# A change to a kernel

A Trainium2 kernel in raw Bass. Each change is traced through the code before it is run; then its result is given, and at the end why.

## The inputs

From the reference program:

~~~python
kernel_name = 'mk_recurrent_d1_jaxref_r8_bba3f3'
~~~

The reference program's inputs, by name, type and shape:

~~~text
L0_attn_x: float32 [8, 256, 256]
L0_attn_g_norm: float32 [256]
L0_attn_Wq: float32 [256, 2048]
L0_attn_Wkv: float32 [256, 256]
L0_attn_Wout: float32 [2048, 256]
L0_attn_g_out: float32 [256]
L0_ffn_Wr: float32 [64, 256]
L0_ffn_router_bias: float32 [64]
L0_ffn_affinity: float32 [64, 4]
L0_ffn_te_W1: float32 [128, 256]
L0_ffn_te_b1: float32 [128]
L0_ffn_te_W2: float32 [4, 128]
L0_ffn_te_b2: float32 [4]
L0_ffn_Wg: float32 [64, 256, 64]
L0_ffn_Wu: float32 [64, 256, 64]
L0_ffn_Wd: float32 [64, 64, 256]
L0_ffn_Sg: float32 [2, 256, 256]
L0_ffn_Su: float32 [2, 256, 256]
L0_ffn_Sd: float32 [2, 256, 256]
~~~

## The kernel

This version passes the check below. Parts that the changes do not touch are left out, as marked.

~~~python
from contextlib import ExitStack
import concourse.bass as bass
from concourse import mybir
F32 = mybir.dt.float32
F32R = mybir.dt.float32r
U32 = mybir.dt.uint32
I32 = mybir.dt.int32
BF16 = mybir.dt.bfloat16
ALU = mybir.AluOpType
ACT = mybir.ActivationFunctionType
AX_X = mybir.AxisListType.X
P = 128
EPS = 1e-5
L2_EPS = 1e-12
SCALE = 16.0
TOPK = 4
def build(nc, x, wq, wkv, wout, g_norm, g_out, wr_t, r_bias, aff_t, w1_t, b1, w2_t, b2, w_expert, w_shared, ident_in, tri_in, iota_in, out):
    B, N, D = x.shape
    HID = wq.shape[1]
    DH = P
    HEADS = HID // DH
    E = wr_t.shape[1]
    ND = w2_t.shape[1]
    F = P // 2
# ... lines 25 to 27 left out
    TOK = B * N
    TT = N // P
    KC = D // P
    TILES = TOK // P
    HP = HEADS // 2
    PAIR = 2 * N
    GT = 4
    NG = TILES // GT
    NB = TOK * TOPK // P + E
    SLOTS = NB * P
    DUOS = NB // 2
    assert TT == 2 and KC == 2 and HP == 8 and PAIR == 512
    x_rows = x.rearrange("b (t p) d -> p (b t) d", p=P)
    out_rows = out.rearrange("b (t p) d -> p (b t) d", p=P)
    slot_x = nc.dram_tensor("slot_x", (SLOTS, D), F32, kind="Internal").ap()
    slot_y = nc.dram_tensor("slot_y", (SLOTS, D), F32, kind="Internal").ap()
    block_expert = nc.dram_tensor("block_expert", (NB, 1), U32, kind="Internal").ap()
    with ExitStack() as whole:
        def sem(name):
            return whole.enter_context(nc.semaphore(name))
        def sbuf(ctx, name, shape, dt=F32):
            return ctx.enter_context(nc.sbuf_tensor(name, shape, dt))
        def psum(ctx, name, shape, dt=F32):
            return ctx.enter_context(nc.psum_tensor(name, shape, dt))
        def bcast(a, shape):
            return a.to_broadcast(shape)
        x_sb = sbuf(whole, "x_sb", [P, TILES, D])
        xn_t = sbuf(whole, "xn_t", [P, KC, TOK])
        attn_out = sbuf(whole, "attn_out", [P, TILES, D])
        ident = sbuf(whole, "ident", [P, P])
        slots = sbuf(whole, "slots", [P, TILES, TOPK], U32)
        gates = sbuf(whole, "gates", [P, TILES, TOPK])
        minus_half = sbuf(whole, "minus_half", [P, 8])
        spare = sbuf(whole, "spare", [P, 8])
        attention = ExitStack()
        xa_t = sbuf(attention, "xa_t", [P, KC, TOK])
        wq_hi = sbuf(attention, "wq_hi", [P, KC, HID], F32R)
        wq_lo = sbuf(attention, "wq_lo", [P, KC, HID], F32R)
        wkv_hi = sbuf(attention, "wkv_hi", [P, KC, 2 * DH], F32R)
        wkv_lo = sbuf(attention, "wkv_lo", [P, KC, 2 * DH], F32R)
        wo_hi = sbuf(attention, "wo_hi", [P, HEADS, D], F32R)
        wo_lo = sbuf(attention, "wo_lo", [P, HEADS, D], F32R)
        g_out_b = sbuf(attention, "g_out_b", [P, D])
# ... lines 71 to 79 stand in the diff
        b1_sb = sbuf(prep, "b1_sb", [P, 1])
        w2_sb = sbuf(prep, "w2_sb", [P, ND])
        b2_b = sbuf(prep, "b2_b", [P, ND])
# ... lines 83 to 92 stand in the diff
        task = sbuf(prep, "task", [P, B, ND])
        task_s = sbuf(prep, "task_s", [P, B])
        dom = sbuf(prep, "dom", [P, B, E])
        dom_part = sbuf(prep, "dom_part", [P, B, E])
        choice = sbuf(prep, "choice", [P, TILES, E])
# ... lines 98 to 104 stand in the diff
        tri_b = sbuf(prep, "tri_b", [P, P], BF16)
        ones_b = sbuf(prep, "ones_b", [P, P], BF16)
        count_i = sbuf(prep, "count_i", [P, E], I32)
        blocks_i = sbuf(prep, "blocks_i", [P, E], I32)
        blocks = sbuf(prep, "blocks", [P, E])
        ends = [sbuf(prep, f"ends{k}", [P, E]) for k in range(2)]
        slot_f = sbuf(prep, "slot_f", [P, TILES, TOPK])
        picked = sbuf(prep, "picked", [P, TILES, TOPK])
        row = sbuf(prep, "row", [P, 3, TILES])
        block_no = sbuf(prep, "block_no", [P, 1])
        owner = sbuf(prep, "owner", [P, 1])
        owner_i = sbuf(prep, "owner_i", [P, 1], U32)
# ... lines 117 to 130 stand in the diff
        wkv_loaded = sem("wkv_loaded")
        wo_loaded = sem("wo_loaded")
        half_set = sem("half_set")
        ln_step = sem("ln_step")
        var_ready = sem("var_ready")
        rstd_ready = sem("rstd_ready")
# ... lines 137 to 146 stand in the diff
        h1_ready = sem("h1_ready")
# ... lines 148 to 167 stand in the diff
                for b in range(B):
                    sp.dma_start(x_sb[:, b * TT:(b + 1) * TT, :], x_rows[:, b * TT:(b + 1) * TT, :]).then_inc(x_loaded, 16)
                sp.dma_start(wq_raw, wq.rearrange("(c p) n -> p c n", p=P)).then_inc(wq_loaded, 16)
# ... lines 171 to 176 stand in the diff
                sp.dma_start(block_expert, owner_i[:, :]).then_inc(owner_stored, 16)
                sp.wait_ge(owner_stored, 16)
                sp.wait_ge(slots_cleared, 16 * (SLOTS // (8 * P)))
            @block.scalar
            def _(act):
                def row_b(a, n):
                    return a.unsqueeze(0).to_broadcast([P, n])
                act.dma_start(ident[:, :], ident_in).then_inc(const_loaded, 16)
                act.dma_start(g_col[:, :], g_norm).then_inc(const_loaded, 16)
                act.dma_start(wr_sb[:, :, :], wr_t.rearrange("(c p) e -> p c e", p=P)).then_inc(const_loaded, 16)
                act.dma_start(w1_sb[:, :, :], w1_t.rearrange("(c p) e -> p c e", p=P)).then_inc(const_loaded, 16)
                act.dma_start(b1_sb[:, :], b1).then_inc(const_loaded, 16)
                act.dma_start(w2_sb[:, :], w2_t).then_inc(const_loaded, 16)
                act.dma_start(b2_b[:, :], row_b(b2, ND)).then_inc(const_loaded, 16)
                act.dma_start(rbias_b[:, :], row_b(r_bias, E)).then_inc(const_loaded, 16)
                act.dma_start(iota_b[:, :], row_b(iota_in[0:E], E)).then_inc(const_loaded, 16)
                act.dma_start(g_out_b[:, :], row_b(g_out, D)).then_inc(const_loaded, 16)
# ... lines 194 to 328 stand in the diff
                then(nc.vector.tensor_reduce(task_s[:, :], task[:, :, :], AX_X, ALU.add))
                then(nc.vector.reciprocal(task_s[:, :], task_s[:, :]))
                then(nc.vector.scalar_tensor_tensor(task[:, :, :], task[:, :, :], 0.5, bcast(task_s[:, :].unsqueeze(2), [P, B, ND]), ALU.mult, ALU.mult))
                for a in range(ND):
                    dst = dom if a == 0 else dom_part
                    then(nc.vector.tensor_tensor(dst[:, :, :], bcast(task[:, :, a].unsqueeze(2), [P, B, E]),
# ... lines 335 to 377 stand in the diff
                a, step = 0, 1
                while step < E:
                    nc.vector.tensor_copy(ends[1 - a][:, 0:step], ends[a][:, 0:step])
                    then(nc.vector.tensor_tensor(ends[1 - a][:, step:E], ends[a][:, step:E], ends[a][:, 0:E - step], ALU.add))
                    a, step = 1 - a, 2 * step
                last_end = ends[a]
                then(nc.vector.tensor_scalar(ends[1 - a][:, :], last_end[:, :], block_no[:, 0:1], None, ALU.is_le))
# ... lines 385 to 396 stand in the diff
        work = ExitStack()
        xs_hi = sbuf(work, "xs_hi", [P, KC, N], F32R)
        xs_lo = sbuf(work, "xs_lo", [P, KC, N], F32R)
        kv_rows = sbuf(work, "kv_rows", [P, TT, 2 * DH])
        k_sq = sbuf(work, "k_sq", [P, TT, DH])
        k_norm = sbuf(work, "k_norm", [P, TT, DH])
        kt_hi = sbuf(work, "kt_hi", [P, N], F32R)
        kt_lo = sbuf(work, "kt_lo", [P, N], F32R)
        v_hi = sbuf(work, "v_hi", [P, TT, DH], F32R)
        v_lo = sbuf(work, "v_lo", [P, TT, DH], F32R)
        QT = 2 * TT
        pick_f = sbuf(work, "pick_f", [P, QT, QT])
        pick_row = sbuf(work, "pick_row", [P, QT, QT], F32R)
        q_sq = sbuf(work, "q_sq", [P, 4, DH])
        q_sum = sbuf(work, "q_sum", [P, 4])
        q_var = sbuf(work, "q_var", [P, 4])
        q_scale = sbuf(work, "q_scale", [P, 4])
        k_sum = sbuf(work, "k_sum", [P, 2])
        k_var = sbuf(work, "k_var", [P, 2])
        k_scale = sbuf(work, "k_scale", [P, 2])
        q_norm = sbuf(work, "q_norm", [P, TT, 2, DH])
        qt_hi = sbuf(work, "qt_hi", [P, 2, PAIR], F32R)
        qt_lo = sbuf(work, "qt_lo", [P, 2, PAIR], F32R)
        w_f = sbuf(work, "w_f", [P, TT, PAIR])
        w_hi = sbuf(work, "w_hi", [P, 2, TT, PAIR], F32R)
        w_lo = sbuf(work, "w_lo", [P, 2, TT, PAIR], F32R)
# ... lines 423 to 430 left out
        row_stage = sbuf(work, "row_stage", [P, 2, D])
        slot_stage = sbuf(work, "slot_stage", [P, 2, TOPK], U32)
        work_ps = ExitStack()
        ps_q = psum(work_ps, "ps_q", [P, TT, 2, DH])
        ps_t = psum(work_ps, "ps_t", [P, PAIR])
        ps_s = psum(work_ps, "ps_s", [P, TT, PAIR])
        ps_av = psum(work_ps, "ps_av", [P, PAIR])
        ps_sum = psum(work_ps, "ps_sum", [P, 512])
        ps_acc = psum(work_ps, "ps_acc", [P, 2, TT, D])
# ... lines 440 to 507 left out
        with nc.Block() as block:
            @block.tensor
            def _(pe):
# ... lines 511 to 514 left out
                def step(b, hp):
# ... lines 516 to 593 left out
                    if live(b, hp, 3):
                        pe.wait_ge(sums_copied, u - 2)
                        nc.tensor.transpose(sum_turned, w_sums[:, :], ident[:, :]).then_inc(sums_turned, 1)
# ... lines 597 to 612 left out
            def _(act):
                def step(b, hp):
                    u = HP * b + hp
                    if hp == 0 and started(b):
# ... lines 617 to 619 left out
                        nc.scalar.activation(xs_hi[:, :, :], xa_t[:, :, cols], ACT.Copy).then_inc(xs_hi_ready, 1)
# ... lines 621 to 626 left out
                    if hp == 1 and started(b):
                        act.wait_ge(k_turned, b + 1)
                        nc.scalar.activation(kt_hi[:, :], ps_t[:, 0:N], ACT.Copy).then_inc(kt_hi_ready, 1)
                    if live(b, hp, 2):
# ... lines 631 to 633 left out
                        nc.scalar.activation(w_hi[:, hp % 2, :, :], w_f[:, :, :], ACT.Copy).then_inc(w_hi_ready, 1)
                    if live(b, hp, 3):
# ... lines 636 to 638 left out
                        nc.scalar.activation(ot_hi[:, (hp + 1) % 2, :], ps_av[:, :], ACT.Copy).then_inc(ot_hi_ready, 1)
                    if hp == 2 and started(b):
                        if not first(b):
                            act.wait_ge(av_done, HP * b)
                        nc.scalar.activation(v_hi[:, :, :], kv_rows[:, :, DH:2 * DH], ACT.Copy).then_inc(v_hi_ready, 1)
                    if live(b, hp, 3):
# ... lines 645 to 647 left out
                        nc.scalar.activation(w_sums[0:QT, :], sum_rows, ACT.Copy).then_inc(sums_copied, 1)
                    if live(b, hp, 1):
# ... lines 650 to 652 left out
                        nc.scalar.activation(qt_hi[:, (hp + 1) % 2, :], ps_t[:, :], ACT.Copy).then_inc(qt_hi_ready, 1)
                    if hp == 0 and started(b):
# ... lines 655 to 658 left out
                        nc.scalar.activation(kv_rows[:, :, :], ps_acc[:, 0, :, :], ACT.Copy).then_inc(kv_copied, 1)
# ... lines 660 to 668 left out
            def _(dve):
# ... lines 670 to 677 left out
                def batch_rows(b, t, count):
                    at = b * TT + t
                    return attn_out[:, at:at + count, :] if isinstance(at, int) else attn_out[:, bass.ds(at, count), :]
                def step(b, hp):
                    u = HP * b + hp
                    if hp == 0 and started(b):
                        dve.wait_ge(xs_hi_ready, b + 1)
                        cols = slice(b * N, (b + 1) * N) if isinstance(b, int) else bass.ds(b * N, N)
                        nc.vector.tensor_tensor(xs_lo[:, :, :], xa_t[:, :, cols], xs_hi[:, :, :].bitcast(F32), ALU.subtract).then_inc(xs_ready, 1)
# ... lines 687 to 693 left out
                    if hp == 5 and not first(b):
# ... lines 695 to 701 left out
                        nc.vector.tensor_tensor(rows, rows, bcast(g_out_b[:, :].unsqueeze(1), [P, TT, D]), ALU.mult).then_inc(out_normed, 1)
                    if hp == 1 and started(b):
                        dve.wait_ge(kt_hi_ready, b + 1)
                        nc.vector.tensor_tensor(kt_lo[:, :], ps_t[:, 0:N], kt_hi[:, :].bitcast(F32), ALU.subtract).then_inc(kt_lo_ready, 1)
                    if live(b, hp, 2):
                        dve.wait_ge(w_hi_ready, u - 1)
                        i = hp % 2
                        nc.vector.tensor_tensor(w_lo[:, i, :, :], w_f[:, :, :], w_hi[:, i, :, :].bitcast(F32), ALU.subtract).then_inc(w_lo_ready, 1)
                    if live(b, hp, 3):
                        i = (hp + 1) % 2
                        dve.wait_ge(ot_hi_ready, u - 2)
                        nc.vector.tensor_tensor(ot_lo[:, i, :], ps_av[:, :], ot_hi[:, i, :].bitcast(F32), ALU.subtract).then_inc(ot_lo_ready, 1)
                    if live(b, hp, 1):
                        i = (hp + 1) % 2
                        dve.wait_ge(qt_hi_ready, u)
                        nc.vector.tensor_tensor(qt_lo[:, i, :], ps_t[:, :], qt_hi[:, i, :].bitcast(F32), ALU.subtract).then_inc(qt_lo_ready, 1)
                    if hp == 0 and started(b):
                        dve.wait_ge(ksq_ready, b + 1)
                        nc.vector.tensor_reduce(k_sum[:, :], k_sq[:, :, :], AX_X, ALU.add).then_inc(k_link, 1)
                        dve.wait_ge(k_link, b + 1)
                        nc.vector.tensor_scalar(k_var[:, :], k_sum[:, :], 1.0 / SCALE, L2_EPS / SCALE, ALU.mult, ALU.add).then_inc(ksum_ready, 1)
                    if started(b):
                        dve.wait_ge(qsq_ready, u + 1)
                        nc.vector.tensor_reduce(q_sum[:, :], q_sq[:, :, :], AX_X, ALU.add).then_inc(q_link, 1)
# ... lines 726 to 738 left out
                    if live(b, hp, 4):
# ... lines 740 to 744 left out
                        for h in range(2):
                            for t in range(TT):
                                rows = batch_rows(of, t, 1).rearrange("p t d -> p (t d)")
                                scale = w_rec[:, hp % 2, h * TT + t:h * TT + t + 1]
# ... lines 749 to 781 left out
            def _(pool):
                def step(b, hp):
                    u = HP * b + hp
                    if hp == 0 and started(b):
                        pool.wait_ge(ksum_ready, b + 1)
                        nc.gpsimd.tensor_tensor(k_scale[:, :], k_var[:, :], minus_half[:, 0:2], ALU.pow).then_inc(kscale_ready, 1)
                    if hp == 2 and started(b):
                        pool.wait_ge(v_hi_ready, b + 1)
                        nc.gpsimd.tensor_tensor(v_lo[:, :, :], kv_rows[:, :, DH:2 * DH], v_hi[:, :, :].bitcast(F32), ALU.subtract).then_inc(v_ready, 1)
                    if started(b):
                        i, k = hp // SEND, hp % SEND
                        pool.wait_ge(rows_staged, 2 * b + i + 1)
                        pool.wait_ge(qsum_ready, u + 1)
                        nc.gpsimd.tensor_tensor(q_scale[:, :], q_var[:, :], minus_half[:, 0:4], ALU.pow).then_inc(qscale_ready, 1)
                        nc.gpsimd.indirect_dma_start(slot_x, bass.IndirectOffsetOnAxis(slot_stage[:, i, k:k + 1], 0), row_stage[:, i, :], None).then_inc(rows_sent[i], 16)
                    if hp == 4 and not first(b):
                        pool.wait_ge(ovar_ready, b)
                        nc.gpsimd.tensor_tensor(o_rstd[:, :], o_var[:, :], minus_half[:, 0:TT], ALU.pow).then_inc(orstd_ready, 1)
# ... lines 800 to 879 left out
        with nc.Block() as block:
            @block.sync
            def _(sp):
# ... lines 883 to 887 left out
                def step(d, i, j):
                    if on(d, 4):
                        sp.wait_ge(xe_turned, d - 3)
                    src = slots_of[d] if isinstance(d, int) else slots_of[bass.ds(d, 1)].rearrange("j p k d -> p (j k) d")
                    sp.dma_start(x_in[:, i, :, :], src).then_inc(xe_loaded[i], 16)
                    if on(d, 4):
                        sp.wait_ge(we_lo_ready, d - 3)
                    for k in range(2):
                        at = owners[0:1, 2 * d + k:2 * d + k + 1] if isinstance(d, int) else owners[0:1, bass.ds(2 * d + k, 1)]
                        e = sp.value_load(at, min_val=0, max_val=E - 1)
                        sp.dma_start(we_raw[:, i, k, :], w_expert[bass.ds(e, 1)].rearrange("e p n -> p (e n)")).then_inc(we_loaded[i], 16)
# ... lines 899 to 901 left out
            def _(pe):
# ... lines 903 to 938 left out
                def step(d, i, j):
# ... lines 940 to 949 left out
                    if on(d, 3):
# ... lines 951 to 955 left out
                        for k in range(2):
                            cols = slice(k * P, (k + 1) * P)
                            dst = ps_y[1 - n][:, k, :]
# ... lines 959 to 961 left out
                    if on(d, 1):
# ... lines 963 to 970 left out
                        for k in range(2):
                            cols = slice(k * P, (k + 1) * P)
                            dst = ps_gu[1 - n][:, cols]
# ... lines 974 to 983 left out
            def _(act):
# ... lines 985 to 993 left out
                def step(d, i, j):
                    n = i % 2
                    early = isinstance(j, int) and j == 0
                    if i == 0 and on(d, 0):
                        if not early:
                            act.wait_ge(su_done, j)
                        cols = slice(j * P, (j + 1) * P) if isinstance(j, int) else bass.ds(j * P, P)
                        nc.scalar.activation(xh[:, :, :], xn_t[:, :, cols], ACT.Copy).then_inc(xh_ready, 1)
                    if i == 1 and on(d, 0):
                        act.wait_ge(sg_done, j + 1)
                        if not early:
                            act.wait_ge(shid_ready, j)
                        nc.scalar.activation(gate_s[:, :], ps_sg[:, :], ACT.Silu).then_inc(sgate_ready, 1)
                    if i == 3 and on(d, 0):
                        act.wait_ge(shid_turned, j + 1)
                        if not early:
                            act.wait_ge(sy_done, j)
                        nc.scalar.activation(hs_hi[:, :, :].rearrange("p h t -> p (h t)"), ps_sg[:, :], ACT.Copy).then_inc(hs_hi_ready, 1)
                    if on(d, 2):
                        act.wait_ge(gu_done, d - 1)
                        if on(d, 4):
                            act.wait_ge(hid_ready, d - 3)
                        nc.scalar.activation(gate_e[F:P, n, :], ps_gu[n][0:F, 0:2 * P], ACT.Silu).then_inc(gate_ready, 1)
                    if on(d, 0):
                        act.wait_ge(xe_turned, d + 1)
                        nc.scalar.activation(xe_hi[:, n, :, :], ps_x[n][:, :, :], ACT.Copy).then_inc(xe_hi_ready, 1)
                    if on(d, 2):
                        act.wait_ge(hid_ready, d - 1)
                        if on(d, 4):
                            act.wait_ge(y_done, d - 3)
                        nc.scalar.activation(he[0:F, n, :], hid_e[:, n, :], ACT.Copy).then_inc(he_hi_ready, 1)
                    if on(d, -1):
                        split_weights(d + 1, (i + 1) % WBUF, j + (i + 1) // WBUF)
                    if on(d, 4):
                        act.wait_ge(y_copied, d - 3)
                        dst = slot_y.rearrange("(j k p) d -> j p k d", k=2, p=P)
                        dst = dst[d - 4] if isinstance(d, int) else dst[bass.ds(d - 4, 1)].rearrange("j p k d -> p (j k) d")
                        act.dma_start(dst, y_out[:, i, :, :]).then_inc(y_stored[i], 16)
# ... lines 1032 to 1035 left out
            def _(pool):
                def step(d, i, j):
                    pool.wait_ge(we_hi_ready, d + 1)
                    nc.gpsimd.tensor_tensor(we_lo[:, i, :, :], we_raw[:, i, :, :], we_hi[:, i, :, :].bitcast(F32), ALU.subtract).then_inc(we_lo_ready, 1)
                duos(pool, step, 0)
            @block.vector
            def _(dve):
                dve.wait_ge(sh_hi_ready, 1)
                nc.vector.tensor_tensor(sh_lo[:, :], sh_raw[:, :], sh_hi[:, :].bitcast(F32), ALU.subtract).then_inc(sh_lo_ready, 1)
                def step(d, i, j):
# ... lines 1046 to 1108 left out
        with nc.Block() as block:
# ... lines 1110 to 1136 left out
            def _(dve):
# ... lines 1138 to 1144 left out
                def body(g, i, first_g, last_g):
# ... lines 1146 to 1151 left out
                    for k in range(TOPK):
                        base = shared_y[:, tile_of(g, i), :].rearrange("p t d -> p (t d)") if k == 0 else total[:, i, :]
                        ins = nc.vector.scalar_tensor_tensor(total[:, i, :], picks[:, i, k, :], gate_now[:, i, k:k + 1], base, ALU.mult, ALU.add)
# ... lines 1155 to 1167 left out
def kernel(L0_attn_x, L0_attn_g_norm, L0_attn_Wq, L0_attn_Wkv, L0_attn_Wout, L0_attn_g_out, L0_ffn_Wr,
# ... lines 1169 to 1174 left out
    E, D, F = L0_ffn_Wg.shape
# ... lines 1176 to 1201 left out
~~~

## The check

Each version is built for the chip and then run in the instruction-level simulator with its race detector on. The run must end, and the outputs must be finite and agree with the reference within bounds. A version can fail by a data race, a semaphore race, a deadlock, NaN or inf, wrong values, a read of memory that it has not written, or a refusal by the build. The simulator fills memory that was never written with NaN and refuses most reads of bytes that still belong to an earlier tile.

## Change 1, to the kernel above

~~~diff
--- before.py
+++ after.py
@@ -71,9 +71,7 @@
         prep = ExitStack()
         wo_raw = sbuf(prep, "wo_raw", [P, HEADS, D])
         wkv_raw = sbuf(prep, "wkv_raw", [P, KC, 2 * DH])
-        xn = sbuf(prep, "xn", [P, TT, D])
-        xa = sbuf(prep, "xa", [P, TT, D])
-        xn_stat = sbuf(prep, "xn_stat", [P, KC, N])
+        xn_stat = sbuf(prep, "xn_stat", [P, 2, KC, N])
         g_col = sbuf(prep, "g_col", [P, KC])
         wr_sb = sbuf(prep, "wr_sb", [P, KC, E])
         w1_sb = sbuf(prep, "w1_sb", [P, KC, P])
@@ -83,10 +81,11 @@
         aff_b = sbuf(prep, "aff_b", [P, ND, E])
         rbias_b = sbuf(prep, "rbias_b", [P, E])
         iota_b = sbuf(prep, "iota_b", [P, E])
-        stats = sbuf(prep, "stats", [P, TT, 6])
-        meanvar = sbuf(prep, "meanvar", [P, TT, 2])
-        var_eps = sbuf(prep, "var_eps", [P, TT])
-        rstd = sbuf(prep, "rstd", [P, TT])
+        stats = sbuf(prep, "stats", [P, TILES, 6])
+        meanvar = sbuf(prep, "meanvar", [P, TILES, 2])
+        var_eps = sbuf(prep, "var_eps", [P, TILES])
+        rstd = sbuf(prep, "rstd", [P, TILES])
+        half_row = sbuf(prep, "half_row", [P, TILES])
         x_sum = sbuf(prep, "x_sum", [P, KC, B])
         raw_logits = sbuf(prep, "raw_logits", [P, TILES, E])
         h1_rep = sbuf(prep, "h1_rep", [P, B, P])
@@ -98,7 +97,8 @@
         top = sbuf(prep, "top", [P, TILES, 8])
         top_at = sbuf(prep, "top_at", [P, TILES, 8], U32)
         top_f = sbuf(prep, "top_f", [P, TILES, 8])
-        part = [sbuf(prep, f"part{k}", [P, TILES, E]) for k in range(2)]
+        parts = sbuf(prep, "parts", [P, TOPK, TILES, E])
+        part = [parts[:, k, :, :] for k in range(TOPK)]
         mask_b = sbuf(prep, "mask_b", [P, TILES, E], BF16)
         before_b = sbuf(prep, "before_b", [P, TILES + 1, E], BF16)
         tri_sb = sbuf(prep, "tri_sb", [P, P])
@@ -117,14 +117,16 @@
         zeros = sbuf(prep, "zeros", [P, D])
         wq_raw = attn_out[:, :, :].rearrange("p t d -> p (t d)").rearrange("p (c n) -> p c n", c=KC)
         hit = [attn_out[:, 4 * k:4 * k + 4, :].rearrange("p a (t e) -> p (a t) e", e=E) for k in range(TOPK)]
+        xa_rows = parts[:, :, :, :].rearrange("p k t e -> p (k t e)").rearrange("p (t d) -> p t d", d=D)
+        assert TOPK * E == D
         prep_ps = ExitStack()
-        ps_xn = psum(prep_ps, "ps_xn", [P, KC, N])
-        ps_xa = psum(prep_ps, "ps_xa", [P, KC, N])
-        ps_logits = psum(prep_ps, "ps_logits", [P, TT, E])
-        ps_h1 = psum(prep_ps, "ps_h1", [P, B])
-        ps_task = psum(prep_ps, "ps_task", [P, B, ND])
+        ps_xn = [psum(prep_ps, f"ps_xn{i}", [P, KC, N]) for i in range(2)]
+        ps_logits = [psum(prep_ps, f"ps_logits{i}", [P, TT, E]) for i in range(2)]
+        ps_small = psum(prep_ps, "ps_small", [P, 512])
+        ps_h1 = ps_small[:, 0:B]
+        ps_task = ps_small[:, B:B + B * ND].rearrange("p (b a) -> p b a", a=ND)
+        ps_count = ps_small[:, P:P + E]
         ps_rank = psum(prep_ps, "ps_rank", [P, TILES, E])
-        ps_count = psum(prep_ps, "ps_count", [P, E])
         x_loaded = sem("x_loaded")
         const_loaded = sem("const_loaded")
         wq_loaded = sem("wq_loaded")
@@ -137,10 +139,11 @@
         xn_ready = sem("xn_ready")
         xa_ready = sem("xa_ready")
         xn_turned = sem("xn_turned")
+        xn_copied = sem("xn_copied")
+        xn_kept = sem("xn_kept")
         xa_turned = sem("xa_turned")
-        xn_copied = sem("xn_copied")
-        xn_summed = sem("xn_summed")
-        xa_copied = sem("xa_copied")
+        xa_kept = sem("xa_kept")
+        x_summed = sem("x_summed")
         logits_done = sem("logits_done")
         logits_copied = sem("logits_copied")
         h1_done = sem("h1_done")
@@ -148,20 +151,40 @@
         task_done = sem("task_done")
         task_max = sem("task_max")
         task_exp = sem("task_exp")
+        row_max = sem("row_max")
         choice_sub = sem("choice_sub")
         choice_exp = sem("choice_exp")
         zeros_set = sem("zeros_set")
         slots_cleared = sem("slots_cleared")
-        row_kept = sem("row_kept")
         tri_ready = sem("tri_ready")
+        hits_ready = sem("hits_ready")
         mask_ready = sem("mask_ready")
         ranked = sem("ranked")
+        score_parts = sem("score_parts")
+        scores_summed = sem("scores_summed")
+        places_ready = sem("places_ready")
+        place_parts = sem("place_parts")
         owner_ready = sem("owner_ready")
         owner_stored = sem("owner_stored")
         hi_split = sem("hi_split")
         lo_split = sem("lo_split")
-        LN_LINKS = 8
         CONSTS = 13
+        def batches(eng, step, late):
+            for b in range(4):
+                step(b, b % 2)
+            if eng is nc.tensor:
+                for b in range(4, B):
+                    step(b, b % 2)
+            else:
+                with eng.Fori(2, B // 2) as j:
+                    for i in range(2):
+                        step(2 * j + i, i)
+            for i in range(late):
+                step(B + i, i % 2)
+        def has(b, lag):
+            return not isinstance(b, int) or 0 <= b - lag < B
+        def of_batch(b, n):
+            return slice(b * n, (b + 1) * n) if isinstance(b, int) else bass.ds(b * n, n)
         with nc.Block() as block:
             @block.sync
             def _(sp):
@@ -171,6 +194,7 @@
                 sp.dma_start(wkv_raw[:, :, :], wkv.rearrange("(c p) n -> p c n", p=P)).then_inc(wkv_loaded, 16)
                 sp.dma_start(wo_raw[:, :, :], wout.rearrange("(h p) n -> p h n", p=P)).then_inc(wo_loaded, 16)
                 sp.wait_ge(zeros_set, 1)
+                sp.wait_ge(const_loaded, 16 * CONSTS)
                 for a in range(SLOTS // (8 * P)):
                     sp.dma_start(slot_x.rearrange("(a p r) d -> a p r d", p=P, r=8)[a], bcast(zeros[:, :].unsqueeze(1), [P, 8, D])).then_inc(slots_cleared, 16)
                 sp.wait_ge(owner_ready, 1)
@@ -194,135 +218,146 @@
                 act.dma_start(aff_b[:, :, :].rearrange("p a e -> p (a e)"), row_b(aff_t.rearrange("a e -> (a e)"), ND * E)).then_inc(const_loaded, 16)
                 act.dma_start(tri_sb[:, :], tri_in).then_inc(const_loaded, 16)
                 act.dma_start(block_no[:, :], iota_in.unsqueeze(1)).then_inc(const_loaded, 16)
-                act.wait_ge(const_loaded, 16 * CONSTS)
-                nc.scalar.activation(tri_b[:, :], tri_sb[:, :], ACT.Copy).then_inc(tri_ready, 1)
-                with act.Fori(0, B) as b:
-                    act.wait_ge(xn_ready, b + 1)
-                    nc.scalar.activation(x_sb[:, bass.ds(b * TT, TT), :], xn[:, :, :], ACT.Copy).then_inc(row_kept, 1)
-                    act.wait_ge(xn_turned, b + 1)
-                    nc.scalar.activation(xn_t[:, :, bass.ds(b * N, N)], ps_xn[:, :, :], ACT.Copy)
-                    act.wait_ge(logits_done, b + 1)
-                    act.wait_ge(xn_summed, b + 1)
-                    nc.scalar.activation(xn_stat[:, :, :], ps_xn[:, :, :], ACT.Copy).then_inc(xn_copied, 1)
-                    act.wait_ge(xa_turned, b + 1)
-                    for c in range(KC):
-                        last = nc.scalar.activation(xa_t[:, c, bass.ds(b * N, N)], ps_xa[:, c, :], ACT.Copy, scale=g_col[:, c:c + 1])
-                    last.then_inc(xa_copied, 1)
-                    act.wait_ge(logits_done, b + 2)
-                    nc.scalar.activation(raw_logits[:, bass.ds(b * TT, TT), :], ps_logits[:, :, :], ACT.Copy).then_inc(logits_copied, 1)
-                act.wait_ge(h1_done, 1)
-                nc.scalar.activation(h1_rep[:, :, :], bcast(ps_h1[:, :].unsqueeze(2), [P, B, P]), ACT.Gelu,
-                                     bias=b1_sb[:, 0:1], scale=1.0 / N).then_inc(h1_ready, 1)
                 act.wait_ge(wq_loaded, 16)
                 nc.scalar.activation(wq_hi[:, :, :], wq_raw, ACT.Copy).then_inc(hi_split, 1)
                 act.wait_ge(wkv_loaded, 16)
                 nc.scalar.activation(wkv_hi[:, :, :], wkv_raw[:, :, :], ACT.Copy).then_inc(hi_split, 1)
+                act.wait_ge(const_loaded, 16 * CONSTS)
+                nc.scalar.activation(tri_b[:, :], tri_sb[:, :], ACT.Copy).then_inc(tri_ready, 1)
+                def step(b, i):
+                    if has(b, 0):
+                        act.wait_ge(xn_turned, b + 1)
+                        if has(b, 2):
+                            act.wait_ge(logits_done, b - 1)
+                        nc.scalar.activation(xn_stat[:, i, :, :], ps_xn[i][:, :, :], ACT.Copy).then_inc(xn_copied, 1)
+                        nc.scalar.activation(xn_t[:, :, of_batch(b, N)], ps_xn[i][:, :, :], ACT.Copy).then_inc(xn_kept, 1)
+                    if has(b, 1):
+                        act.wait_ge(logits_done, b)
+                        nc.scalar.activation(raw_logits[:, of_batch(b - 1, TT), :], ps_logits[1 - i][:, :, :], ACT.Copy).then_inc(logits_copied, 1)
+                batches(act, step, 1)
+                act.wait_ge(h1_done, 1)
+                nc.scalar.activation(h1_rep[:, :, :], bcast(ps_h1.unsqueeze(2), [P, B, P]), ACT.Gelu,
+                                     bias=b1_sb[:, 0:1], scale=1.0 / N).then_inc(h1_ready, 1)
                 act.wait_ge(wo_loaded, 16)
                 nc.scalar.activation(wo_hi[:, :, :], wo_raw[:, :, :], ACT.Copy).then_inc(hi_split, 1)
                 act.wait_ge(task_max, 1)
                 nc.scalar.activation(task[:, :, :], task[:, :, :], ACT.Exp).then_inc(task_exp, 1)
+                def turn_step(b, i):
+                    act.wait_ge(xa_turned, b + 1)
+                    for c in range(KC):
+                        last = nc.scalar.activation(xa_t[:, c, of_batch(b, N)], ps_xn[i][:, c, :], ACT.Copy, scale=g_col[:, c:c + 1])
+                    last.then_inc(xa_kept, 1)
+                batches(act, turn_step, 0)
                 act.wait_ge(choice_sub, 1)
                 nc.scalar.activation(raw_logits[:, :, :], raw_logits[:, :, :], ACT.Exp).then_inc(choice_exp, 1)
             @block.gpsimd
             def _(pool):
+                nc.gpsimd.memset(half_row[:, :], -0.5).then_inc(half_set, 1)
                 nc.gpsimd.memset(minus_half[:, :], -0.5).then_inc(half_set, 1)
                 nc.gpsimd.memset(zeros[:, :], 0.0).then_inc(zeros_set, 1)
-                pool.wait_ge(half_set, 1)
-                with pool.Fori(0, B) as b:
-                    for k in range(2):
-                        pool.wait_ge(var_ready, 2 * b + k + 1)
-                        nc.gpsimd.tensor_tensor(rstd[:, :], var_eps[:, :], minus_half[:, 0:TT], ALU.pow).then_inc(rstd_ready, 1)
+                pool.wait_ge(half_set, 2)
+                pool.wait_ge(var_ready, 1)
+                nc.gpsimd.tensor_tensor(rstd[:, :], var_eps[:, :], half_row[:, :], ALU.pow).then_inc(rstd_ready, 1)
+                pool.wait_ge(hi_split, 2)
+                nc.gpsimd.tensor_tensor(wkv_lo[:, :, :], wkv_raw[:, :, :], wkv_hi[:, :, :].bitcast(F32), ALU.subtract).then_inc(lo_split, 1)
+                nc.gpsimd.tensor_tensor(wq_lo[:, 0, :], wq_raw[:, 0, :], wq_hi[:, 0, :].bitcast(F32), ALU.subtract).then_inc(lo_split, 1)
+                pool.wait_ge(var_ready, 2)
+                nc.gpsimd.tensor_tensor(rstd[:, :], var_eps[:, :], half_row[:, :], ALU.pow).then_inc(rstd_ready, 1)
+                nc.gpsimd.tensor_tensor(wq_lo[:, 1, :], wq_raw[:, 1, :], wq_hi[:, 1, :].bitcast(F32), ALU.subtract).then_inc(lo_split, 1)
+                pool.wait_ge(row_max, 1)
+                nc.gpsimd.tensor_tensor(raw_logits[:, :, :], raw_logits[:, :, :], bcast(row[:, 0, :].unsqueeze(2), [P, TILES, E]), ALU.subtract).then_inc(choice_sub, 1)
                 pool.wait_ge(hi_split, 3)
                 nc.gpsimd.tensor_tensor(wo_lo[:, :, :], wo_raw[:, :, :], wo_hi[:, :, :].bitcast(F32), ALU.subtract).then_inc(lo_split, 1)
+                pool.wait_ge(hits_ready, 1)
+                pool.wait_ge(mask_ready, 1)
+                pool.wait_ge(choice_exp, 1)
+                for k in range(TOPK):
+                    nc.gpsimd.tensor_tensor(part[k], hit[k], raw_logits[:, :, :], ALU.mult).then_inc(score_parts, 1)
+                pool.wait_ge(places_ready, 1)
+                pool.wait_ge(scores_summed, 1)
+                nc.gpsimd.tensor_tensor(part[3], hit[3], choice[:, :, :], ALU.mult).then_inc(place_parts, 1)
             @block.tensor
             def _(pe):
+                def step(b, i):
+                    if has(b, 0):
+                        pe.wait_ge(xn_ready, b + 1)
+                        if has(b, 2):
+                            pe.wait_ge(xn_kept, b - 1)
+                        for c in range(KC):
+                            for t in range(TT):
+                                at = b * TT + t
+                                src = x_sb[:, at, c * P:(c + 1) * P]
+                                last = nc.tensor.transpose(ps_xn[i][:, c, t * P:(t + 1) * P], src, ident[:, :])
+                        last.then_inc(xn_turned, 1)
+                    if has(b, 1):
+                        pe.wait_ge(xn_copied, b)
+                        if has(b, 3):
+                            pe.wait_ge(logits_copied, b - 2)
+                        for t in range(TT):
+                            for c in range(KC):
+                                last = nc.tensor.matmul(ps_logits[1 - i][:, t, :], xn_stat[:, 1 - i, c, t * P:(t + 1) * P], wr_sb[:, c, :],
+                                                        start=(c == 0), stop=(c == KC - 1))
+                        last.then_inc(logits_done, 1)
                 pe.wait_ge(const_loaded, 16 * CONSTS)
-                with pe.Fori(0, B) as b:
-                    pe.wait_ge(xn_ready, b + 1)
-                    pe.wait_ge(xn_copied, b + 1)
-                    for c in range(KC):
-                        for t in range(TT):
-                            last = nc.tensor.transpose(ps_xn[:, c, t * P:(t + 1) * P], xn[:, t, c * P:(c + 1) * P], ident[:, :])
-                    last.then_inc(xn_turned, 1)
-                    pe.wait_ge(xa_ready, b + 1)
-                    pe.wait_ge(xa_copied, b + 1)
-                    for c in range(KC):
-                        for t in range(TT):
-                            last = nc.tensor.transpose(ps_xa[:, c, t * P:(t + 1) * P], xa[:, t, c * P:(c + 1) * P], ident[:, :])
-                    last.then_inc(xa_turned, 1)
-                    pe.wait_ge(xn_copied, b + 2)
-                    pe.wait_ge(logits_copied, b + 1)
-                    for t in range(TT):
-                        for c in range(KC):
-                            last = nc.tensor.matmul(ps_logits[:, t, :], xn_stat[:, c, t * P:(t + 1) * P], wr_sb[:, c, :],
-                                                    start=(c == 0), stop=(c == KC - 1))
-                    last.then_inc(logits_done, 1)
-                pe.wait_ge(xn_summed, B + 1)
+                batches(nc.tensor, step, 1)
+                pe.wait_ge(x_summed, B // 2)
                 for c in range(KC):
-                    last = nc.tensor.matmul(ps_h1[:, :], w1_sb[:, c, :], x_sum[:, c, :], start=(c == 0), stop=(c == KC - 1))
+                    last = nc.tensor.matmul(ps_h1, w1_sb[:, c, :], x_sum[:, c, :], start=(c == 0), stop=(c == KC - 1))
                 last.then_inc(h1_done, 1)
                 pe.wait_ge(h1_ready, 1)
                 for b in range(B):
                     last = nc.tensor.matmul(ps_task[:, b, :], h1_rep[:, b, :], w2_sb[:, :], start=True, stop=True)
                 last.then_inc(task_done, 1)
+                def turn_step(b, i):
+                    pe.wait_ge(xa_ready, b + 1)
+                    if has(b, 2):
+                        pe.wait_ge(xa_kept, b - 1)
+                    else:
+                        pe.wait_ge(xn_kept, B)
+                    for c in range(KC):
+                        for t in range(TT):
+                            at = b * TT + t
+                            src = xa_rows[:, at, c * P:(c + 1) * P]
+                            last = nc.tensor.transpose(ps_xn[i][:, c, t * P:(t + 1) * P], src, ident[:, :])
+                    last.then_inc(xa_turned, 1)
+                batches(nc.tensor, turn_step, 0)
                 pe.wait_ge(tri_ready, 2)
-                pe.wait_ge(mask_ready, 1)
+                pe.wait_ge(mask_ready, 2)
                 for h in range(2):
                     tiles = slice(h * TILES // 2, (h + 1) * TILES // 2)
                     nc.tensor.matmul(ps_rank[:, tiles, :], tri_b[:, :], mask_b[:, tiles, :], start=True, stop=False)
                     nc.tensor.matmul(ps_rank[:, tiles, :], ones_b[:, :], before_b[:, tiles, :], start=False, stop=True)
-                nc.tensor.matmul(ps_count[:, :], ones_b[:, :], before_b[:, TILES, :], start=True, stop=True).then_inc(ranked, 1)
+                nc.tensor.matmul(ps_count, ones_b[:, :], before_b[:, TILES, :], start=True, stop=True).then_inc(ranked, 1)
             @block.vector
             def _(dve):
-                for k, s in enumerate((xn_summed, xn_copied, xa_copied, logits_done, logits_copied)):
-                    nc.vector.memset(spare[:, k:k + 1], 0.0).then_inc(s, 1)
+                chain = [0]
+                def then(ins):
+                    chain[0] += 1
+                    ins.then_inc(ln_step, 1)
+                    dve.wait_ge(ln_step, chain[0])
                 nc.vector.memset(ones_b[:, :], 1.0).then_inc(tri_ready, 1)
                 nc.vector.memset(before_b[:, 0, :], 0.0)
                 dve.wait_ge(x_loaded, 16 * B)
-                with dve.Fori(0, B) as b:
-                    links = [0]
-                    def link(ins):
-                        links[0] += 1
-                        ins.then_inc(ln_step, 1)
-                        dve.wait_ge(ln_step, b * LN_LINKS + links[0])
-                    for k, (dst, ready) in enumerate(((xn, xn_ready), (xa, xa_ready))):
-                        for t in range(TT):
-                            src = x_sb[:, bass.ds(b * TT + t, 1), :].rearrange("p a d -> p (a d)") if k == 0 else xn[:, t, :]
-                            last = nc.vector.bn_stats(stats[:, t, :], src)
-                        link(last)
-                        nc.vector.memset(spare[:, 7:8], 0.0)
-                        for t in range(TT):
-                            last = nc.vector.bn_aggr(meanvar[:, t, :], stats[:, t, :])
-                        link(last)
-                        nc.vector.tensor_scalar(var_eps[:, :], meanvar[:, :, 1], EPS, None, ALU.add).then_inc(var_ready, 1)
-                        dve.wait_ge(rstd_ready, 2 * b + k + 1)
-                        for t in range(TT):
-                            src = x_sb[:, bass.ds(b * TT + t, 1), :].rearrange("p a d -> p (a d)") if k == 0 else xn[:, t, :]
-                            last = nc.vector.tensor_scalar(dst[:, t, :], src, meanvar[:, t, 0:1], rstd[:, t:t + 1], ALU.subtract, ALU.mult)
-                            if t == 0:
-                                link(last)
-                        last.then_inc(ready, 1)
-                        dve.wait_ge(ready, b + 1)
-                        if k == 0:
-                            dve.wait_ge(xn_copied, b + 2)
-                            red = nc.vector.tensor_reduce(x_sum[:, :, bass.ds(b, 1)].rearrange("p c o -> p (c o)"), xn_stat[:, :, :], AX_X, ALU.add)
-                            red.then_inc(xn_summed, 1)
-                            link(nc.vector.memset(spare[:, 5:6], 0.0))
-                    dve.wait_ge(xa_turned, b + 1)
-                    dve.wait_ge(row_kept, b + 1)
-                    link(nc.vector.memset(spare[:, 6:7], 0.0))
-                    assert links[0] == LN_LINKS, links
-                chain = [0]
-                route_step = sem("route_step")
-                def then(ins):
-                    chain[0] += 1
-                    ins.then_inc(route_step, 1)
-                    dve.wait_ge(route_step, chain[0])
-                dve.wait_ge(hi_split, 2)
-                then(nc.vector.tensor_tensor(wq_lo[:, :, :], wq_raw, wq_hi[:, :, :].bitcast(F32), ALU.subtract))
-                nc.vector.tensor_tensor(wkv_lo[:, :, :], wkv_raw[:, :, :], wkv_hi[:, :, :].bitcast(F32), ALU.subtract)
+                for k, (dst, ready) in enumerate(((x_sb, xn_ready), (xa_rows, xa_ready))):
+                    for t in range(TILES):
+                        last = nc.vector.bn_stats(stats[:, t, :], x_sb[:, t, :])
+                    then(last)
+                    for t in range(TILES):
+                        last = nc.vector.bn_aggr(meanvar[:, t, :], stats[:, t, :])
+                    then(last)
+                    nc.vector.tensor_scalar(var_eps[:, :], meanvar[:, :, 1], EPS, None, ALU.add).then_inc(var_ready, 1)
+                    dve.wait_ge(rstd_ready, k + 1)
+                    for t in range(TILES):
+                        last = nc.vector.tensor_scalar(dst[:, t, :], x_sb[:, t, :], meanvar[:, t, 0:1], rstd[:, t:t + 1], ALU.subtract, ALU.mult)
+                        if t % TT == TT - 1:
+                            last.then_inc(ready, 1)
+                    dve.wait_ge(ready, B)
+                for q in range(B // 2):
+                    dve.wait_ge(xn_kept, 2 * q + 2)
+                    nc.vector.tensor_reduce(x_sum[:, :, 2 * q:2 * q + 2], xn_t[:, :, 2 * q * N:(2 * q + 2) * N].rearrange("p c (b n) -> p c b n", b=2),
+                                            AX_X, ALU.add).then_inc(x_summed, 1)
                 dve.wait_ge(task_done, 1)
-                then(nc.vector.tensor_tensor(task[:, :, :], ps_task[:, :, :], bcast(b2_b[:, :].unsqueeze(1), [P, B, ND]), ALU.add))
+                then(nc.vector.tensor_tensor(task[:, :, :], ps_task, bcast(b2_b[:, :].unsqueeze(1), [P, B, ND]), ALU.add))
                 then(nc.vector.tensor_reduce(task_s[:, :], task[:, :, :], AX_X, ALU.max))
                 nc.vector.tensor_tensor(task[:, :, :], task[:, :, :], bcast(task_s[:, :].unsqueeze(2), [P, B, ND]), ALU.subtract).then_inc(task_max, 1)
                 dve.wait_ge(task_exp, 1)
@@ -335,43 +370,39 @@
                                                  bcast(aff_b[:, a, :].unsqueeze(1), [P, B, E]), ALU.mult))
                     if a:
                         then(nc.vector.tensor_tensor(dom[:, :, :], dom[:, :, :], dom_part[:, :, :], ALU.add))
-                dve.wait_ge(logits_copied, B + 1)
+                dve.wait_ge(logits_copied, B)
                 logits4 = raw_logits[:, :, :].rearrange("p (b t) e -> p b t e", t=TT)
                 for t in range(TT):
-                    then(nc.vector.tensor_tensor(logits4[:, :, t, :], logits4[:, :, t, :], dom[:, :, :], ALU.add))
+                    last = nc.vector.tensor_tensor(logits4[:, :, t, :], logits4[:, :, t, :], dom[:, :, :], ALU.add)
+                then(last)
                 then(nc.vector.tensor_tensor(choice[:, :, :], raw_logits[:, :, :], bcast(rbias_b[:, :].unsqueeze(1), [P, TILES, E]), ALU.add))
-                then(nc.vector.tensor_reduce(row[:, 0, :], raw_logits[:, :, :], AX_X, ALU.max))
-                nc.vector.tensor_tensor(raw_logits[:, :, :], raw_logits[:, :, :], bcast(row[:, 0, :].unsqueeze(2), [P, TILES, E]), ALU.subtract).then_inc(choice_sub, 1)
+                nc.vector.tensor_reduce(row[:, 0, :], raw_logits[:, :, :], AX_X, ALU.max).then_inc(row_max, 1)
                 for t in range(TILES):
-                    then(nc.vector.max(top[:, t, :], choice[:, t, :]))
+                    last = nc.vector.max(top[:, t, :], choice[:, t, :])
+                then(last)
+                for t in range(TILES):
                     last = nc.vector.max_index(top_at[:, t, :], top[:, t, :], choice[:, t, :])
                 then(last)
                 then(nc.vector.tensor_copy(top_f[:, :, :], top_at[:, :, :]))
+                dve.wait_ge(lo_split, 3)
                 for k in range(TOPK):
                     last = nc.vector.tensor_tensor(hit[k], bcast(iota_b[:, :].unsqueeze(1), [P, TILES, E]),
                                                    bcast(top_f[:, :, k].unsqueeze(2), [P, TILES, E]), ALU.is_equal)
+                last.then_inc(hits_ready, 1)
+                dve.wait_ge(hits_ready, 1)
+                dve.wait_ge(xa_turned, B)
+                for k in range(2):
+                    last = nc.vector.tensor_tensor(part[k], hit[2 * k], hit[2 * k + 1], ALU.add)
                 then(last)
-                for k in range(2):
-                    last = nc.vector.tensor_tensor(part[k][:, :, :], hit[2 * k], hit[2 * k + 1], ALU.add)
-                then(last)
-                then(nc.vector.tensor_tensor(mask_b[:, :, :], part[0][:, :, :], part[1][:, :, :], ALU.add))
+                nc.vector.tensor_tensor(mask_b[:, :, :], part[0], part[1], ALU.add).then_inc(mask_ready, 1)
+                dve.wait_ge(mask_ready, 1)
                 for t in range(TILES):
                     last = nc.vector.tensor_tensor(before_b[:, t + 1, :], before_b[:, t, :], mask_b[:, t, :], ALU.add)
                     if t < TILES - 1:
                         then(last)
                 last.then_inc(mask_ready, 1)
-                dve.wait_ge(choice_exp, 1)
-                then(nc.vector.tensor_reduce(row[:, 1, :], raw_logits[:, :, :], AX_X, ALU.add))
-                for k in range(TOPK):
-                    then(nc.vector.tensor_tensor(part[k % 2][:, :, :], hit[k], raw_logits[:, :, :], ALU.mult))
-                    last = nc.vector.tensor_reduce(picked[:, :, k], part[k % 2][:, :, :], AX_X, ALU.add)
-                then(last)
-                then(nc.vector.tensor_reduce(row[:, 0, :], picked[:, :, :], AX_X, ALU.add))
-                then(nc.vector.scalar_tensor_tensor(row[:, 2, :], row[:, 1, :], 1e-8, row[:, 0, :], ALU.mult, ALU.add))
-                then(nc.vector.reciprocal(row[:, 1, :], row[:, 2, :]))
-                nc.vector.tensor_tensor(gates[:, :, :], picked[:, :, :], bcast(row[:, 1, :].unsqueeze(2), [P, TILES, TOPK]), ALU.mult)
                 dve.wait_ge(ranked, 1)
-                then(nc.vector.tensor_scalar(count_i[:, :], ps_count[:, :], float(P - 1), None, ALU.add))
+                then(nc.vector.tensor_scalar(count_i[:, :], ps_count, float(P - 1), None, ALU.add))
                 then(nc.vector.tensor_scalar(blocks_i[:, :], count_i[:, :], 7, None, ALU.arith_shift_right))
                 then(nc.vector.tensor_copy(blocks[:, :], blocks_i[:, :]))
                 then(nc.vector.tensor_copy(ends[0][:, :], blocks[:, :]))
@@ -385,12 +416,27 @@
                 then(nc.vector.tensor_reduce(owner[:, :], ends[1 - a][:, :], AX_X, ALU.add))
                 nc.vector.tensor_scalar(owner_i[:, :], owner[:, :], float(E - 1), None, ALU.min).then_inc(owner_ready, 1)
                 then(nc.vector.tensor_tensor(blocks[:, :], last_end[:, :], blocks[:, :], ALU.subtract))
-                then(nc.vector.scalar_tensor_tensor(choice[:, :, :], bcast(blocks[:, :].unsqueeze(1), [P, TILES, E]), float(P),
-                                                    ps_rank[:, :, :], ALU.mult, ALU.add))
+                nc.vector.scalar_tensor_tensor(choice[:, :, :], bcast(blocks[:, :].unsqueeze(1), [P, TILES, E]), float(P),
+                                               ps_rank[:, :, :], ALU.mult, ALU.add).then_inc(places_ready, 1)
+                dve.wait_ge(choice_exp, 1)
+                nc.vector.tensor_reduce(row[:, 1, :], raw_logits[:, :, :], AX_X, ALU.add)
                 for k in range(TOPK):
-                    then(nc.vector.tensor_tensor(part[k % 2][:, :, :], hit[k], choice[:, :, :], ALU.mult))
-                    last = nc.vector.tensor_reduce(slot_f[:, :, k], part[k % 2][:, :, :], AX_X, ALU.add)
+                    dve.wait_ge(score_parts, k + 1)
+                    last = nc.vector.tensor_reduce(picked[:, :, k], part[k], AX_X, ALU.add)
+                last.then_inc(scores_summed, 1)
+                dve.wait_ge(scores_summed, 1)
+                dve.wait_ge(places_ready, 1)
+                for k in range(TOPK - 1):
+                    last = nc.vector.tensor_tensor(part[k], hit[k], choice[:, :, :], ALU.mult)
                 then(last)
+                for k in range(TOPK - 1):
+                    last = nc.vector.tensor_reduce(slot_f[:, :, k], part[k], AX_X, ALU.add)
+                then(nc.vector.tensor_reduce(row[:, 0, :], picked[:, :, :], AX_X, ALU.add))
+                then(nc.vector.scalar_tensor_tensor(row[:, 2, :], row[:, 1, :], 1e-8, row[:, 0, :], ALU.mult, ALU.add))
+                then(nc.vector.reciprocal(row[:, 1, :], row[:, 2, :]))
+                nc.vector.tensor_tensor(gates[:, :, :], picked[:, :, :], bcast(row[:, 1, :].unsqueeze(2), [P, TILES, TOPK]), ALU.mult)
+                dve.wait_ge(place_parts, 1)
+                then(nc.vector.tensor_reduce(slot_f[:, :, TOPK - 1], part[TOPK - 1], AX_X, ALU.add))
                 nc.vector.tensor_copy(slots[:, :, :], slot_f[:, :, :])
         prep_ps.close()
         prep.close()
~~~

### Trace

1. Hunks in order.
- `xn`, `xa` go; `xn_stat` gets two slots.
- `stats`, `meanvar`, `var_eps`, `rstd` grow to TILES; `half_row` is new.
- `part` becomes four views of `parts`.
- `xa_rows` aliases `parts`; `ps_xn`, `ps_logits` are doubled; `ps_h1`, `ps_task`, `ps_count` share `ps_small`.
- Semaphores: `xn_kept`, `xa_kept`, `x_summed`, `row_max`, `hits_ready`, `score_parts`, `scores_summed`, `places_ready`, `place_parts` are new; helpers `batches`, `has`, `of_batch`.
- SP waits for `const_loaded`.
- ACT, GpSimd, PE, DVE bodies are rewritten; layer norm runs in place on `x_sb`; pre-increments go.
- Routing products move partly to GpSimd.

2. Sizes. `wq_raw` views `attn_out` as KC×HID = 2×2048 = 4096 floats, so TILES·256 = 4096, TILES = 16, B = 8, E = 64. PSUM: `ps_xn` 2 banks, `ps_rank` 4 KiB (2 banks), `ps_small` 1 bank, each `ps_logits` 512 B. At most 7 banks. Whether the two `ps_logits` share a bank depends on allocator behaviour that is not printed. SBUF grows mainly by `parts` +8 KiB and `xn_stat` +2 KiB, less 4 KiB for `xn`, `xa`. GpSimd operands are all SBUF.

3. First pipeline. `batches` gives b = 0..3 unrolled, 4..7 (unrolled on PE; on ACT `Fori(2, 4)`, b = 2j+i), then b = 8 with i = 0.
- PE overwrite of `ps_xn[i]` at b=2 waits `xn_kept` ≥ 1, the second ACT read of batch 0; the first read, signalled by `xn_copied` ≥ 1, was already awaited at PE step 1. At b=7: `xn_kept` ≥ 6, batch 5.
- ACT write of `xn_stat[:, i]` at b=2 waits `logits_done` ≥ 1, the matmuls on batch 0. Closed.
- PE write of `ps_logits[1-i]` at b=3 (batch 2) waits `logits_copied` ≥ 1, batch 0. At b=8: ≥ 6, batch 5, same slot as batch 7.
- Totals: `logits_copied` reaches 8, matching `dve.wait_ge(logits_copied, B)`. Deadlock? ACT step b needs `xn_turned` b+1 and `logits_done` b, both from PE step b, which needs only ACT steps up to b−1. No cycle.

4. Layer norm. In pass k=0 each `tensor_scalar` rewrites `x_sb[:, t]` after `rstd_ready` ≥ 1, which follows both `then` links. `xn_ready` is attached only to odd t; does tile t=0 count as finished when t=1 signals? The Trainium skill page "PSUM — Partial Sum Buffer" states VectorE's queue is strict FIFO and that engine-attached increments fire on completion; the removed code had `if t == 0: link(last)`, which separated its two writes. This is a thinner ordering than before, noted as a risk. Pass k=1 reads `x_sb` after `dve.wait_ge(ready, B)`; `var_eps` is rewritten after `rstd_ready` ≥ 1; GpSimd rewrites `rstd` after `var_ready` ≥ 2. All ordered.

5. `ps_small`. Matmul into `ps_h1`, ACT read after `h1_done`, `ps_task` matmuls after `h1_ready`, DVE read after `task_done`. Each `ps_task` matmul has `start=True, stop=True`, so clearing bits harms no open group. `ps_count` is written after `mask_ready` ≥ 2, long after the DVE read of `ps_task`. The bank is never shared in time. `x_sum`: `xn_kept` ≥ 2q+2, PE waits `x_summed` ≥ 4.

6. Aliases. `hit` overwrites `wq_raw`: readers are ACT (`hi_split` 1) and GpSimd; `dve.wait_ge(lo_split, 3)` counts wkv, wq0, wq1, the first three increments. `part[0..1]` overwrite `xa_rows` after `dve.wait_ge(xa_turned, B)`; GpSimd's `part[k]` writes follow `mask_ready` ≥ 1, which follows that wait. `turn_step` b=0,1 wait `xn_kept` ≥ 8; b=2 waits `xa_kept` ≥ 1. ACT reaches `turn_step` after `task_max`, which needs `task_done`, issued by PE before its own `turn_step`. No cycle here either.

7. `raw_logits` subtraction, moved to GpSimd. DVE reads it in `then(choice = ...)`, then in the max reduce carrying `row_max`; GpSimd waits `row_max` ≥ 1. ACT Exp waits `choice_sub`; readers wait `choice_exp`. Ordered.

8. `choice` rewrite with `places_ready`: earlier readers `max`, `max_index` are closed by `then(last)`. GpSimd writes `part[3]` again after `scores_summed` ≥ 1 and `places_ready` ≥ 1; DVE reads after `place_parts` ≥ 1. `part[0..2]` rewritten after `scores_summed`, whose reduces waited `score_parts` 1..4.

9. `row[:, 0]`: GpSimd's read is finished before `choice_sub`, then `choice_exp`, which DVE waits on before rewriting. `row[:, 1]` is written without a link, but `scores_summed` and two `then` waits on later DVE instructions lie before its read. `slot_f[:, :, 0..2]` likewise precede later links.

10. Same-engine neighbours without waits. ACT: two reads of one bank, different outputs. DVE `logits4` writes for t=0,1 touch disjoint rows. GpSimd `wq_lo` halves are disjoint. `blocks` is linked before the `choice` op. `reciprocal(row[:,1])` follows the linked read. `memset(before_b[:, 0])` has many links before its read. `gates` and `slots` are left to the block end as before. No unlinked read-after-write is found.

11. Semaphore ambiguity. `mask_ready` has two increments from DVE; the second follows `dve.wait_ge(mask_ready, 1)`, so value 1 means `mask_b` only. `half_set` ≥ 2 needs both. `score_parts` ≥ k+1 and `lo_split` ≥ 3 rest on one GpSimd stream: each core runs its share in order, so instruction k+1 cannot be complete on all cores before k, per the completion rule in the Trainium skill page "GPSIMD Engine Reference". For `lo_split`, the fourth increment (`wo_lo`) comes after `row_max`, without a wait on the third. `hi_split` ≥ 2: the `wo_hi` increment follows from the same ACT stream. `ln_step` now counts only `chain`, from zero. `tri_ready` ≥ 2 needs both writers.

12. Removed waits: `row_kept` guarded a copy that is gone; `spare` memsets carried pre-increments, and every wait value has been lowered to match (step 3). `memset(spare[:, 7:8])` between `bn_stats` link and `bn_aggr` goes with no data role in the printed lines. `ps_logits` bank: with both tiles in one bank, PE at b=2 writing slot 1 would overlap ACT reading slot 0 from its step 1, since PE waits only `xn_copied` ≥ 2... corrected: `xn_copied` 2 fires in ACT step 1 before that step's `raw_logits` copy, so the two can overlap in time, and safety needs separate banks. The passing code allocated seven tensors including tiny ones; placement is not printed, so no verdict rests on it.

13. Weighing. No certain fault follows from the printed lines. The riskiest new access is PE writing `ps_logits[1 - i]` while ACT reads the other slot; same-slot reuse is closed by `pe.wait_ge(logits_copied, b - 2)`, and cross-slot safety needs distinct banks. Next are SBUF growth and grouped increments. The forecast is a pass, with a race or a refusal for space as the alternatives.

Verdict before the run: it passes the check (chance of passing: 66 in 100).

### Result

The version passed the check.

## Why change 1 passed

A near version failed with a data race:

~~~text
PsumBankConflict: PSUM bank conflict (core 0): Activation READ(ps_logits) and the earlier PE WRITE(ps_logits) both use PSUM bank 2, partitions 0-31, and nothing orders them: the earlier instruction is PE instruction #20 and engine Activation is only synchronized with PE instructions through #12.
Prior Instruction I-302 :  PE Matmult out=[dt.float32@ps_logits_set+192:[[256, 128], [1, 64]]] in=[dt.float32@wr_sb_set+64:[[128, 128], [1, 64]], dt.float32@xn_stat_set+896:[[1024, 128], [1, 128]]] start_tensor_calc=False stop_tensor_calc=True tile_size=(128, 128) tile_position=(0, 0)  update:S[logits_done]++1
[cut]
~~~

From that version to this one (the hunks that bear on the fault; 4 others are left out):

~~~diff
--- before.py
+++ after.py
@@ -122,9 +122,10 @@
         prep_ps = ExitStack()
         ps_xn = [psum(prep_ps, f"ps_xn{i}", [P, KC, N]) for i in range(2)]
-        ps_logits = psum(prep_ps, "ps_logits", [P, 2, TT, E])
-        ps_h1 = psum(prep_ps, "ps_h1", [P, B])
-        ps_task = psum(prep_ps, "ps_task", [P, B, ND])
+        ps_logits = [psum(prep_ps, f"ps_logits{i}", [P, TT, E]) for i in range(2)]
+        ps_small = psum(prep_ps, "ps_small", [P, 512])
+        ps_h1 = ps_small[:, 0:B]
+        ps_task = ps_small[:, B:B + B * ND].rearrange("p (b a) -> p b a", a=ND)
+        ps_count = ps_small[:, P:P + E]
         ps_rank = psum(prep_ps, "ps_rank", [P, TILES, E])
-        ps_count = psum(prep_ps, "ps_count", [P, E])
         x_loaded = sem("x_loaded")
         const_loaded = sem("const_loaded")
@@ -233,8 +234,8 @@
                     if has(b, 1):
                         act.wait_ge(logits_done, b)
-                        nc.scalar.activation(raw_logits[:, of_batch(b - 1, TT), :], ps_logits[:, 1 - i, :, :], ACT.Copy).then_inc(logits_copied, 1)
+                        nc.scalar.activation(raw_logits[:, of_batch(b - 1, TT), :], ps_logits[1 - i][:, :, :], ACT.Copy).then_inc(logits_copied, 1)
                 batches(act, step, 1)
                 act.wait_ge(h1_done, 1)
-                nc.scalar.activation(h1_rep[:, :, :], bcast(ps_h1[:, :].unsqueeze(2), [P, B, P]), ACT.Gelu,
+                nc.scalar.activation(h1_rep[:, :, :], bcast(ps_h1.unsqueeze(2), [P, B, P]), ACT.Gelu,
                                      bias=b1_sb[:, 0:1], scale=1.0 / N).then_inc(h1_ready, 1)
                 act.wait_ge(wo_loaded, 16)
@@ -295,5 +296,5 @@
                         for t in range(TT):
                             for c in range(KC):
-                                last = nc.tensor.matmul(ps_logits[:, 1 - i, t, :], xn_stat[:, 1 - i, c, t * P:(t + 1) * P], wr_sb[:, c, :],
+                                last = nc.tensor.matmul(ps_logits[1 - i][:, t, :], xn_stat[:, 1 - i, c, t * P:(t + 1) * P], wr_sb[:, c, :],
                                                         start=(c == 0), stop=(c == KC - 1))
                         last.then_inc(logits_done, 1)
~~~

The weakest place is the logits double buffer. PE's write of `ps_logits[1 - i]` waits on `pe.wait_ge(logits_copied, b - 2)`, which covers only the previous read of the same slot. ACT's read of the other slot stays unordered against it.

In the near version both slots lay in one tensor, `psum(prep_ps, "ps_logits", [P, 2, TT, E])`: 2×2×64×4 = 1024 bytes per partition, inside one 2 KiB bank. The message names I-302 at `ps_logits_set+192`, which is slot 1, t = 1 (128 + 64) with `logits_done`. It is PE instruction #20, the last matmul of batch 1. ACT was synchronized only through #12, the last matmul of batch 0, so the ACT side is the `raw_logits` copy of slot 0 after `act.wait_ge(logits_done, b)` at b = 1.

The deciding rule comes from the message and from the Trainium skill page "PSUM — Partial Sum Buffer": two engines on one bank × quadrant collide, even at different addresses.

The line that keeps this version right is `ps_logits = [psum(prep_ps, f"ps_logits{i}", [P, TT, E]) for i in range(2)]`. The waits are unchanged, so the pass shows that the checker found the two tensors in separate banks. `ps_small` likely frees banks for this: 2 + 2 + 1 + 2 = 7. A chip run: not run.

The trace in hindsight. Steps 12 and 13 decided it: they found the PE write and ACT read on opposite `ps_logits` slots unordered and made safety depend on distinct banks, the fault of the near version. Steps 2 and 12 left bank placement open; the pass settles it for the simulator, and also settles SBUF space and step 4's `xn_ready` increment on odd t only. Step 2's sizes were derived from shapes and asserts, and agree with the message's row of 256 and 64 columns. Step 9's claim on `slot_f[:, :, 0..2]` holds through the later `then` links. Step 10's remark on `gates` and `slots` rested on the block's end, whose behaviour is not printed.

To carry over. When a change double-buffers a PSUM tile so that PE writes one slot while ACT or DVE reads the other, compute each slot's bytes and check that the slots lie in different banks or quadrants. Waits that guard only same-slot reuse leave two slots of one bank unordered.
